# A change to a kernel

A Trainium2 kernel in raw Bass. Each change is traced through the code before it is run; then its result is given, and at the end why.

## The inputs

The reference program's inputs, by name, type and shape:

~~~text
L0_attn_x: float32 [2, 1024, 128]
L0_attn_W_q: float32 [128, 128]
L0_attn_W_k: float32 [128, 128]
L0_attn_W_v: float32 [128, 128]
L0_attn_W_o: float32 [128, 128]
L0_ffn_ln_gamma: float32 [128]
L0_ffn_ln_beta: float32 [128]
L0_ffn_fc1_q: int32 [128, 512]
L0_ffn_fc1_scales: float32 [1, 512]
L0_ffn_fc1_bias: float32 [512]
L0_ffn_fc2_q: int32 [512, 128]
L0_ffn_fc2_scales: float32 [4, 128]
L0_ffn_fc2_bias: float32 [128]
L1_attn_ln_gamma: float32 [128]
L1_attn_ln_beta: float32 [128]
L1_attn_Wq: float32 [128, 128]
L1_attn_bq: float32 [128]
L1_attn_Wk: float32 [128, 128]
L1_attn_bk: float32 [128]
L1_attn_Wv: float32 [128, 128]
L1_attn_bv: float32 [128]
L1_attn_Wo: float32 [128, 128]
L1_attn_bo: float32 [128]
L1_attn_mu: float32 [1, 1, 1, 1]
L1_ffn_w_gate: int32 [384, 128]
L1_ffn_w_up: int32 [384, 128]
L1_ffn_w_down: int32 [128, 384]
L2_attn_norm1_g: float32 [128]
L2_attn_norm1_b: float32 [128]
L2_attn_qkv_w: float32 [384, 128]
L2_attn_proj_w: float32 [128, 128]
L2_attn_proj_b: float32 [128]
L2_attn_norm2_g: float32 [128]
L2_attn_norm2_b: float32 [128]
L2_attn_fc1_w: float32 [512, 128]
L2_attn_fc1_b: float32 [512]
L2_attn_fc2_w: float32 [128, 512]
L2_attn_fc2_b: float32 [128]
L2_ffn_gate_w: float32 [16, 128]
L2_ffn_gate_bias: float32 [16]
L2_ffn_gate_proj: float32 [16, 176, 128]
L2_ffn_up_proj: float32 [16, 176, 128]
L2_ffn_down_proj: float32 [16, 128, 176]
L2_ffn_shared_gate_w: float32 [352, 128]
L2_ffn_shared_up_w: float32 [352, 128]
L2_ffn_shared_down_w: float32 [128, 352]
L3_attn_Wq: float32 [128, 128]
L3_attn_bq: float32 [128]
L3_attn_Wk: float32 [128, 128]
L3_attn_bk: float32 [128]
L3_attn_Wv: float32 [128, 128]
L3_attn_bv: float32 [128]
L3_attn_Wo: float32 [128, 128]
L3_attn_bo: float32 [128]
L3_ffn_Wr: float32 [128, 8]
L3_ffn_br: float32 [8]
L3_ffn_W1: float32 [8, 128, 512]
L3_ffn_b1: float32 [8, 512]
L3_ffn_W2: float32 [8, 512, 128]
L3_ffn_b2: float32 [8, 128]
~~~

## The kernel

This version passes the check below. Parts that the changes do not touch are left out, as marked.

~~~python
import concourse.bass as bass
from concourse import mybir
from contextlib import ExitStack
F32 = mybir.dt.float32
BF16 = mybir.dt.bfloat16
I32 = mybir.dt.int32
ALU = mybir.AluOpType
ACT = mybir.ActivationFunctionType
AX = mybir.AxisListType
P = 128
D = 128
B = 2
S = 1024
TOK = B * S
NT = TOK // P
CH = 512
NC = TOK // CH
TPC = CH // P
H = 16
HD = D // H
HG = 4
NG = B * H // HG
KT = S // P
QH = S // CH
VC = 16
TERMS = 6
ROWS = TERMS * HD
SHIFT = 3
Q_PART = (0, 0, 0, 1, 1, 2)
K_PART = (0, 1, 2, 0, 1, 0)
BF16_BIG = 0xF180
BF16_ONE = 0x3F80
SCORE_SCALE = float(HD) ** -0.5
EPS = 1e-5
# ... lines 35 to 39 left out
COLS = dict(g0=0, b0=1, s1=2, fb1=6, g1=10, bb1=11, bq1=12, bk1=13, mu=14, g2a=15, b2a=16,
            g2b=17, b2b=18, fb2=19, bq3=23, bk3=24, eb1=25, eb2=57)
NCOLS = 65
RW = dict(fc2b=0, bv1=128, bo1=256, pb2=384, fc2b2=512, bkv3=640, bo3=896)
NROWS = 1024
WM = dict(q0=0, qs0=1, k0=2, ks0=3, v0=4, o0=5, q1=6, k1=7, v1=8, o1=9, q2=10, kv2=11, p2=13,
          q3=14, kv3=15, o3=17)
NW = 18
def sandwich(nc, x, w, cols, rows, rope, fc1q, fc2q, s2row, l1int, l2fc, r2w, r2b, moe2, moe2sel,
             r3w, r3b, moe3a, moe3b, consts, out, only=None):
    def on(n):
        return only is None or n == only
    ctx = ExitStack()
    with ctx:
        def sb(name, shape, dt=F32):
            return ctx.enter_context(nc.sbuf_tensor(name, shape, dt))
        def sem(name):
            return ctx.enter_context(nc.semaphore(name))
        X = sb("X", [P, TOK])
        XH = sb("XH", [P, TOK])
        XN = sb("XN", [P, TOK])
        hT = sb("hT", [P, TOK])
        ARENA = sb("ARENA", [P, 32768])
        QS = [sb(f"QS{i}", [P, 2, S], BF16) for i in range(2)]
        KZ = [sb("KZ0", [P, HG, S], BF16)[:, :, :], hT[:, :].bitcast(BF16).rearrange("p (h n) -> p h n", h=HG)]
        Vg = [sb(f"Vg{i}", [P, KT, HG, VC]) for i in range(2)]
        OS = sb("OS", [P, CH])
        NM = [sb(f"NM{i}", [P, HG * KT]) for i in range(2)]
        NR = sb("NR", [P, HG * KT])
        NB = [sb(f"NB{i}", [P, SHIFT, HG * KT], BF16) for i in range(2)]
        MT = sb("MT", [SHIFT * HG * KT, P], BF16)
        R4 = sb("R4", [P, TPC, HG])
        NMU = sb("NMU", [P, 1])
        W = sb("W", [P, NW, D])
        C = sb("C", [P, NCOLS])
        RWS = sb("RWS", [1, NROWS])
# ... lines 76 to 80 left out
        STY, STX = sb("STY", [P, NT * 6]), sb("STX", [P, NT * 6])
        MVY, MVX = sb("MVY", [P, NT, 2]), sb("MVX", [P, NT, 2])
        SDY, SDX, SDK = sb("SDY", [P, NT]), sb("SDX", [P, NT]), sb("SDK", [P, NT])
        RSY, RSX, RSK = sb("RSY", [P, NT]), sb("RSX", [P, NT]), sb("RSK", [P, NT])
        NBY, NBX = sb("NBY", [P, NT]), sb("NBX", [P, NT])
        ZERO = sb("ZERO", [P, 32])
        EPSC = sb("EPSC", [P, 3])
        PS = ctx.enter_context(nc.psum_tensor("PS", [P, 8 * CH], F32))
        def bank(i, a=0, b=CH):
            return PS[:, i * CH + a:i * CH + b]
        Yp = PS[:, 4 * CH:8 * CH]
        Vall = XH
        AT = XN
        def tile(buf, t):
            if isinstance(t, int):
                return buf[:, t * D:(t + 1) * D]
            return buf[:, bass.ds(t * D, D)]
        def chunk(buf, c):
            if isinstance(c, int):
                return buf[:, c * CH:(c + 1) * CH]
            return buf[:, bass.ds(c * CH, CH)]
        def col(name, n=0):
            return C[:, COLS[name] + n:COLS[name] + n + 1]
        def arena(at, n):
            return ARENA[:, at:at + n]
        PB = [arena(2048 * i, 2048).rearrange("p (h q) -> p h q", h=HG) for i in range(3)]
        COS = arena(6144, S)
        SIN = arena(6144 + S, S)
        PARTS = ARENA[:, 24576:24576 + 6144].bitcast(BF16).rearrange("p (m t n) -> p m t n", m=2, t=3)
        TA = arena(14336, CH)
        TB = arena(14336 + CH, CH)
        QF = [arena(30720, CH), arena(30720 + CH, CH)]
        qx = nc.dram_tensor("qx", (B * H, ROWS + SHIFT, S), BF16, kind="Internal").ap()
        kx = nc.dram_tensor("kx", (B * H, ROWS, S), BF16, kind="Internal").ap()
        mx = nc.dram_tensor("mx", (2, SHIFT * HG * KT, P), BF16, kind="Internal").ap()
# ... lines 116 to 135 left out
            def __init__(self, eng, s):
                self.eng, self.s, self.n = eng, s, 0
            def mark(self, ins):
                ins.then_inc(self.s, 1)
                self.n += 1
            def wait(self):
                self.eng.wait_ge(self.s, self.n)
            def link(self, ins):
                self.mark(ins)
                self.wait()
        class Edge:
            def __init__(self, y=None, y0=0, y_at=4, add=None, inner=False, turn=True, eps2=None,
                         keep=False, scale=1.0, bias=None):
                self.y, self.y0, self.y_at, self.add, self.inner = y, y0, y_at, add, inner
                self.turn, self.eps2, self.keep, self.scale, self.bias = turn, eps2, keep, scale, bias
                self.norm_y = y is not None and not inner
                self.n_y, self.n_x = n_edge
                n_edge[0] += NC * self.norm_y
                n_edge[1] += NC * turn
            def stream(self):
                return XH if self.inner else X
        def dve_stats(dve, own, st, mv, src, c):
            for t in range(c * TPC, c * TPC + TPC):
                ins = dve.bn_stats(st[:, t * 6:t * 6 + 6], src(t))
            own.link(ins)
            for t in range(c * TPC, c * TPC + TPC):
                ins = dve.bn_aggr(mv[:, t, :], st[:, t * 6:t * 6 + 6])
            return ins
        def dve_scales(dve, own, mv, sd, rs, nb, c):
            k = slice(c * TPC, c * TPC + TPC)
            own.link(dve.reciprocal(rs[:, k], sd[:, k]))
            return dve.scalar_tensor_tensor(out=nb[:, k], in0=mv[:, k, 0], scalar=-1.0, in1=rs[:, k],
                                            op0=ALU.mult, op1=ALU.mult)
        def dve_edge(dve, own, e):
            def y_stats(c):
                dve.wait_ge(e.y, e.y0 + c + 1)
                if e.add is not None:
                    own.link(dve.scalar_tensor_tensor(out=chunk(XH, c), in0=bank(e.y_at + c), scalar=e.add,
                                                      in1=chunk(XH, c), op0=ALU.mult, op1=ALU.add))
                src = (lambda t: tile(XH, t)) if e.add is not None else (lambda t: tile(Yp, t))
                dve_stats(dve, own, STY, MVY, src, c).then_inc(y_var, 1)
            def y_scales(c):
                dve.wait_ge(y_root, e.n_y + c + 1)
                dve_scales(dve, own, MVY, SDY, RSY, NBY, c).then_inc(y_scale, 1)
            def x_stats(c):
                if e.norm_y:
                    dve.wait_ge(y_norm, e.n_y + c + 1)
                    own.link(dve.tensor_tensor(chunk(X, c), chunk(X, c), chunk(XN, c), ALU.add))
                elif e.inner:
                    dve.wait_ge(e.y, e.y0 + c + 1)
                    own.link(dve.tensor_tensor(chunk(XH, c), chunk(XH, c), bank(e.y_at + c), ALU.add))
                else:
                    dve.wait_ge(x_in[c], 16)
                if e.turn:
                    dve_stats(dve, own, STX, MVX, lambda t: tile(e.stream(), t), c).then_inc(x_var, 1)
            def x_scales(c):
                dve.wait_ge(x_root, e.n_x + c + 1)
                dve_scales(dve, own, MVX, SDX, RSX, NBX, c).then_inc(x_scale, 1)
# ... lines 194 to 209 left out
            def root(sd, mv, c, bias, scale=1.0):
                k = slice(c * TPC, c * TPC + TPC)
                return act.activation(sd[:, k], mv[:, k, 1], ACT.Sqrt, bias=bias, scale=scale)
            def apply(src, rs, nb, c):
                for t in range(c * TPC, c * TPC + TPC):
                    ins = act.activation(tile(XN, t), tile(src, t), ACT.Identity, scale=rs[:, t:t + 1],
                                         bias=nb[:, t:t + 1])
                return ins
            def y_roots(c):
                act.wait_ge(y_var, e.n_y + c + 1)
                root(SDY, MVY, c, EPSC[:, 0:1]).then_inc(y_root, 1)
            def y_apply(c):
                act.wait_ge(y_scale, e.n_y + c + 1)
                apply(Yp if e.add is None else XH, RSY, NBY, c).then_inc(y_norm, 1)
            def x_roots(c):
                act.wait_ge(x_var, e.n_x + c + 1)
                if e.keep:
                    root(SDK, MVX, c, EPSC[:, 0:1])
                if e.eps2 is None:
                    ins = root(SDX, MVX, c, EPSC[:, 0:1])
                else:
                    ins = root(SDX, MVX, c, EPSC[:, e.eps2:e.eps2 + 1], 1.0 + EPS2[e.eps2])
                ins.then_inc(x_root, 1)
            def x_apply(c):
                act.wait_ge(x_scale, e.n_x + c + 1)
                apply(e.stream(), RSX, NBX, c).then_inc(xn_ready, 1)
            def turned(c):
                act.wait_ge(xt_ready, e.n_x + c + 1)
                if e.bias is None:
                    ins = act.activation(chunk(hT, c), bank(c), ACT.Copy)
                else:
                    ins = act.activation(chunk(hT, c), bank(c), ACT.Identity, scale=e.scale, bias=e.bias)
                ins.then_inc(h_ready, 1)
# ... lines 243 to 254 left out
        def pe_edge(pe, e):
            if e.turn:
                for c in range(NC):
                    pe.wait_ge(xn_ready, e.n_x + c + 1)
                    for t in range(c * TPC, c * TPC + TPC):
                        ins = pe.transpose(PS[:, t * D:(t + 1) * D], tile(XN, t), ident[:, :])
                    ins.then_inc(xt_ready, 1)
        A = {}
        BASE = 1
        def sems(L, names):
            for nm in names.split():
                A[L, nm] = sem(f"L{L}_{nm}")
        COMMON = "proj qf rope pads1 part0 res part1 part2 vt vall q_wr ld0 ld1 vg o_sb ot ot_free aT aTs "
        sems(0, COMMON + "a_mm a_red b_mm b_exp pv nm nmt mt m_wr m_ld0 m_ld1")
        sems(1, COMMON + "s_mm s_act mul pv")
        def group_rows(t, g, hh):
            v = t.rearrange("(g p x) r n -> g x r p n", p=2, x=2)
            if isinstance(g, int):
                return v[g, hh]
            return v[bass.ds(g, 1), hh].rearrange("g r p n -> (g r) p n")
        def gcols(buf, g, a, b):
            if isinstance(g, int):
                return buf[:, g * 256 + a:g * 256 + b]
            return buf[:, bass.ds(g * 256 + a, b - a)]
        def group_place(g, qh):
            v = AT[:, :].rearrange("p (b a i g e) -> p b a g i e", b=B, a=QH, i=TPC, g=HG)
            if isinstance(g, int):
                w = v[:, g // HG, qh, g % HG]
            else:
                w = v[:, bass.ds(g // HG, 1), qh, bass.ds(g % HG, 1)].rearrange("p b g i e -> p (b g i) e")
            return w.rearrange("p i (h d) -> p i h d", h=HG)
        def pe_values(pe, L, n_h, vbias):
            pe.wait_ge(h_ready, n_h)
            if vbias is not None:
                pe.wait_ge(cbase, NBASE)
            for t in range(NT):
                dst = PS[:, 4 * CH + t * D:4 * CH + (t + 1) * D]
                ins = pe.matmul(dst, tile(hT, t), W[:, WM[f"v{L}"], :], start=True, stop=vbias is None)
                if vbias is not None:
                    ins = pe.matmul(dst, ones1[:, :], RWS[:, vbias:vbias + D], start=False, stop=True)
                if t % TPC == TPC - 1:
                    ins.then_inc(A[L, "vt"], 1)
        def act_values(act, L):
            dst = Vall[:, :].rearrange("p (b g k e) -> p b g k e", b=B, g=HG, k=KT)
            for c in range(NC):
                act.wait_ge(A[L, "vt"], c + 1)
                k0 = (c % QH) * TPC
                act.activation(dst[:, c // QH, :, k0:k0 + TPC, :],
                               bank(4 + c).rearrange("p (k g e) -> p g k e", k=TPC, g=HG), ACT.Copy)\
                   .then_inc(A[L, "vall"], 1)
        def pool_group_values(pool, L, g, par):
            pool.tensor_copy(Vg[par][:, :, :, 0:HD],
                             gcols(Vall, g, 0, 256).rearrange("p (k h d) -> p k h d", k=KT, h=HG))\
                .then_inc(A[L, "vg"], 1)
        def pe_project(pe, L, mats):
            for c in range(NC):
                if c == 1:
                    pe.wait_ge(A[L, "vall"], NC)
                if c >= 2:
                    pe.wait_ge(A[L, "qf"], 2 * (c - 1))
                for m, name in enumerate(mats):
                    ins = pe.matmul(bank(4 * (c % 2) + m), W[:, WM[name], :], chunk(hT, c),
                                    start=True, stop=True)
                ins.then_inc(A[L, "proj"], 1)
# ... lines 319 to 332 left out
        def act_split_one(act, L, i):
            c, m = divmod(i, 2)
            dst = PARTS[:, m, :, c * CH:(c + 1) * CH]
            act.wait_ge(A[L, "qf"], i + 1)
            act.activation(dst[:, 0], QF[m], ACT.Copy).then_inc(A[L, "part0"], 1)
            act.wait_ge(A[L, "res"], i + 1)
            act.activation(dst[:, 1], QF[m], ACT.Copy).then_inc(A[L, "part1"], 1)
        def act_split(act, L):
            for i in range(2 * NC):
                act_split_one(act, L, i)
        def act_bias_split(act, L):
            for i in range(2 * NC):
                c, m = divmod(i, 2)
                act.wait_ge(A[L, "proj"], c + 1)
                if i >= 2:
                    act.wait_ge(A[L, "part2"], i - 1)
                act.activation(QF[m], bank(4 * (c % 2) + m), ACT.Identity,
                               bias=col(("bq1", "bk1")[m])).then_inc(A[L, "qf"], 1)
                act_split_one(act, L, i)
        def pool_split(pool, L):
            for i in range(2 * NC):
                c, m = divmod(i, 2)
                dst = PARTS[:, m, :, c * CH:(c + 1) * CH]
                pool.wait_ge(A[L, "part0"], i + 1)
                pool.tensor_tensor(QF[m], QF[m], dst[:, 0], ALU.subtract).then_inc(A[L, "res"], 1)
                pool.wait_ge(A[L, "res"], i + 1)
                pool.wait_ge(A[L, "part1"], i + 1)
                pool.tensor_tensor(dst[:, 2], QF[m], dst[:, 1], ALU.subtract)\
                    .then_inc(A[L, "part2"], 1)
        def sp_stack(sp, L, b):
            sp.wait_ge(A[L, "part2"], 2 * QH * (b + 1))
            for m, (dst, parts) in enumerate(((qx, Q_PART), (kx, K_PART))):
                for t, part in enumerate(parts):
                    sp.dma_start(dst[b * H:(b + 1) * H, t * HD:(t + 1) * HD, :],
                                 PARTS[:, m, part, b * S:(b + 1) * S]).then_inc(A[L, "q_wr"], 16)
            sp.wait_ge(A[L, "q_wr"], 16 * 2 * TERMS * (b + 1))
        def sp_stacks(sp, L):
            sp_stack(sp, L, 0)
            sp_load_group(sp, L, 0, 0)
            sp_stack(sp, L, 1)
            sp.wait_ge(A[L, "pads1"], 4)
        def sp_load_group(sp, L, g, par):
            for hh in range(2):
                keys = KZ[par].rearrange("r (p x) n -> r x p n", x=2)[:, hh]
                for dst, rows, src in ((QS[par], ROWS + SHIFT, qx), (keys, ROWS, kx)):
                    sp.dma_start(dst[64 * hh:64 * hh + rows, :, :], group_rows(src, g, hh))\
                      .then_inc(A[L, f"ld{par}"], 16)
        LD = 64
        def pool_key_pads(pool, keys, ready):
            keys = keys.rearrange("r (p x) n -> r x p n", x=2)
            for hh in range(2):
                other = 64 - 64 * hh
                pool.memset(keys[other:other + 64, hh], 0.0).then_inc(ready, 1)
                pool.wait_ge(ready, 2 * hh + 1)
                pool.memset(keys[64 * hh + 32:64 * hh + 64, hh], 1.0).then_inc(ready, 1)
                pool.wait_ge(ready, 2 * hh + 2)
        def act_out(act, L, g, qh, pv):
            act.wait_ge(A[L, "pv"], pv)
            act.wait_ge(A[L, "ot"], BASE + QH * g + qh)
            act.activation(OS[:, :], bank(6), ACT.Copy).then_inc(A[L, "o_sb"], 1)
        def pe_out(pe, L, g, qh):
            pe.wait_ge(A[L, "o_sb"], BASE + QH * g + qh + 1)
            pe.wait_ge(A[L, "ot_free"], BASE + QH * g + qh)
            for i in range(TPC):
                ins = pe.transpose(bank(7, i * P, i * P + P), OS[:, i * P:i * P + P], ident[:, :])
            ins.then_inc(A[L, "ot"], 1)
        def dve_out(dve, own, L, g, qh):
            dve.wait_ge(A[L, "ot"], BASE + QH * g + qh + 1)
            v = bank(7).rearrange("p (i h e) -> p i h e", i=TPC, h=HG)
            dve.reciprocal(R4[:, :, :], v[:, :, :, HD]).then_inc(A[L, "rope"], 1)
            rope0 = 2 * NC if L == 0 else 0
            dve.wait_ge(A[L, "rope"], rope0 + QH * g + qh + 1)
            dve.tensor_tensor(group_place(g, qh),
                              v[:, :, :, 0:HD], R4[:, :, :].unsqueeze(3).broadcast_to([P, TPC, HG, HD]),
                              ALU.mult).then_inc(A[L, "ot_free"], 1)
        def pe_attention_end(pe, L, out_w, bias):
            pe.wait_ge(A[L, "ot_free"], BASE + QH * NG)
            for t in range(NT):
                ins = pe.transpose(PS[:, t * D:(t + 1) * D], tile(AT, t), ident[:, :])
                if t % TPC == TPC - 1:
                    ins.then_inc(A[L, "aT"], 1)
            for t in range(NT):
                if t % TPC == 0:
                    pe.wait_ge(A[L, "aTs"], t // TPC + 1)
                pe_y(pe, t, [(tile(hT, t), W[:, WM[out_w], :])], bias)
        def pe_y(pe, t, pairs, bias, at=4 * CH, ready=None):
            dst = PS[:, at + t * D:at + (t + 1) * D]
            for n, (a, b) in enumerate(pairs):
                ins = pe.matmul(dst, a, b, start=n == 0, stop=bias is None and n == len(pairs) - 1)
            if bias is not None:
                ins = pe.matmul(dst, ones1[:, :], RWS[:, bias:bias + D], start=False, stop=True)
            if t % TPC == TPC - 1:
                ins.then_inc(ready or y_ready, 1)
        def act_attention_end(act, L):
            for c in range(NC):
                act.wait_ge(A[L, "aT"], c + 1)
                act.activation(chunk(hT, c), bank(c), ACT.Copy).then_inc(A[L, "aTs"], 1)
        STEPS = [(0, kt) for kt in range(TPC)] + [(1, kt) for kt in (0, 4, 5, 6, 7, 1, 2, 3)]
        NSTEP = len(STEPS)
        NU = HG * KT
        EXP0, PV0 = 1, 2
        UNITS = [0, 4, 4, 4, 4, 4, 4, 4, 4, 0, 0, 0]
        UNIT0 = [sum(UNITS[:s]) for s in range(NSTEP + 1)]
        TURN_MAX = 10
        TURN0 = 6
        def operands(par, h):
            return QS[par][:, h // 2, :], KZ[par][:, h, :]
        def pe_max_unit(pe, g, par, u):
            h, qt = divmod(u, KT)
            q, k = operands(par, h)
            at = (u % 2) * 2 * CH
            n = (qt + 1) * P
            if not (isinstance(g, int) and g == 0 and u < 2):
                pe.wait_ge(A[0, "a_red"], NU * g + u - 1)
            for lo in range(0, n, CH):
                hi = min(n, lo + CH)
                diag = lo <= qt * P < hi
                ins = pe.matmul(PS[:, at + lo:at + hi], q[:, qt * P:qt * P + P], k[:, lo:hi],
                                start=True, stop=not diag)
                if diag:
                    ins = pe.matmul(PS[:, at + qt * P:at + qt * P + P], identb[:, :], maskA[:, :],
                                    start=False, stop=True)
            ins.then_inc(A[0, "a_mm"], 1)
        def dve_max_unit(dve, g, par, u):
            h, qt = divmod(u, KT)
            at = (u % 2) * 2 * CH
            dve.wait_ge(A[0, "a_mm"], NU * g + u + 1)
            dve.tensor_reduce(out=NM[par][:, u:u + 1], in_=PS[:, at:at + (qt + 1) * P], axis=AX.X,
                              op=ALU.max, negate=True).then_inc(A[0, "a_red"], 1)
        def dve_max_parts(dve, g, par):
            dve.wait_ge(A[0, "a_red"], NU * g + NU)
            dve.tensor_copy(NB[par][:, 0], NM[par][:, :]).then_inc(A[0, "nm"], 1)
            dve.wait_ge(A[0, "nm"], 4 * g + 1)
            dve.tensor_tensor(NR[:, :], NM[par][:, :], NB[par][:, 0], ALU.subtract).then_inc(A[0, "nm"], 1)
            dve.wait_ge(A[0, "nm"], 4 * g + 2)
            dve.tensor_copy(NB[par][:, 1], NR[:, :]).then_inc(A[0, "nm"], 1)
            dve.wait_ge(A[0, "nm"], 4 * g + 3)
            dve.tensor_tensor(NB[par][:, 2], NR[:, :], NB[par][:, 1], ALU.subtract).then_inc(A[0, "nm"], 1)
        NROW = SHIFT * NU
        def pe_max_turn(pe, g, par, outs):
            pe.wait_ge(A[0, "nm"], 4 * g + 4)
            if outs is not None:
                pe.wait_ge(A[0, "ot_free"], BASE + outs)
            pe.transpose(bank(7).bitcast(BF16)[0:NROW, 0:P], NB[par][:, :, :].rearrange("p t n -> p (t n)"),
                         identb[:, :]).then_inc(A[0, "nmt"], 1)
        def act_max_rows(act, g):
            act.wait_ge(A[0, "nmt"], g + 1)
            act.wait_ge(A[0, "m_wr"], BASE + 16 * g)
            act.activation(MT[:, :], bank(7).bitcast(BF16)[0:NROW, 0:P], ACT.Copy)\
               .then_inc(A[0, "mt"], 1)
        def sp_max_rows(sp, g, par):
            sp.wait_ge(A[0, "mt"], g + 1)
            sp.dma_start(mx[par], MT[:, :]).then_inc(A[0, "m_wr"], 16)
            sp.wait_ge(A[0, "m_wr"], BASE + 16 * g + 16)
            v = mx[par].rearrange("(t p x k) q -> x t p (k q)", t=SHIFT, p=2, x=2)
            for hh in range(2):
                sp.dma_start(QS[par][64 * hh + ROWS:64 * hh + ROWS + SHIFT, :, :], v[hh])\
                  .then_inc(A[0, f"m_ld{par}"], 16)
        def pe_scores(pe, g, par, s, heads):
            qh, kt = STEPS[s]
            q0 = max(0, kt * P - qh * CH)
            for h in heads:
                q, k = operands(par, h)
                pe.wait_ge(A[0, "b_exp"], HG * NSTEP * g + HG * s + h - 1 + EXP0)
                diag = kt // TPC == qh
                ins = pe.matmul(bank(4 + h % 2, q0), k[:, kt * P:kt * P + P],
                                q[:, qh * CH + q0:qh * CH + CH], start=True, stop=not diag)
                if diag:
                    ins = pe.matmul(bank(4 + h % 2, q0, q0 + P), identb[:, :], maskB[:, :],
                                    start=False, stop=True)
                ins.then_inc(A[0, "b_mm"], 1)
        def act_weights(act, g, s):
            qh, kt = STEPS[s]
            q0 = max(0, kt * P - qh * CH)
            act.wait_ge(A[0, "pv"], NSTEP * g + s - 2 + PV0)
            for h in range(HG):
                act.wait_ge(A[0, "b_mm"], BASE + HG * NSTEP * g + HG * s + h + 1)
                act.activation(PB[s % 3][:, h, q0:CH], bank(4 + h % 2, q0), ACT.Exp, scale=SCORE_SCALE)\
                   .then_inc(A[0, "b_exp"], 1)
        def pe_weighted(pe, g, par, s):
            qh, kt = STEPS[s]
            q0 = max(0, kt * P - qh * CH)
            pe.wait_ge(A[0, "b_exp"], HG * (NSTEP * g + s + 1) + EXP0)
            if kt == 0:
                pe.wait_ge(A[0, "o_sb"], BASE + QH * g + qh)
                pe.wait_ge(A[0, "vg"], g + 1)
            last = s + 1 in HALF
            for h in range(HG):
                ins = pe.matmul(PS[32 * h:32 * h + VC, 6 * CH + q0:7 * CH], Vg[par][:, kt, h, :],
                                PB[s % 3][:, h, q0:CH], start=kt == 0, stop=last)
            ins.then_inc(A[0, "pv"], 1)
        HALF = [TPC, NSTEP]
        def pe_causal(pe, g, par, i, more):
            pe.wait_ge(A[0, f"m_ld{par}"], 32 * (i + 1))
            for s in range(NSTEP):
                units = list(range(UNIT0[s], UNIT0[s + 1])) if more else []
                if units and units[0] == 0:
                    pe.wait_ge(A[0, f"ld{1 - par}"], LD * (i + 1 + par))
                def unit():
                    if units:
                        pe_max_unit(pe, g + 1, 1 - par, units.pop(0))
                if more and s == TURN_MAX:
                    pe_max_turn(pe, g + 1, 1 - par, QH * g + 1)
                pe_scores(pe, g, par, s, (0, 1))
                unit()
                pe_scores(pe, g, par, s, (2,))
                unit()
                pe_scores(pe, g, par, s, (3,))
                if s:
                    pe_weighted(pe, g, par, s - 1)
                if s == TURN0:
                    pe_out(pe, 0, g, 0)
                while units:
                    unit()
            pe_weighted(pe, g, par, NSTEP - 1)
            if more:
                pe.wait_ge(A[0, "mt"], g + 2)
            pe_out(pe, 0, g, 1)
        def dve_causal(dve, own, g, par, more):
            for s in range(NSTEP):
                if s == TURN0:
                    dve_out(dve, own, 0, g, 0)
                if more:
                    for u in range(UNIT0[s], UNIT0[s + 1]):
                        dve_max_unit(dve, g + 1, 1 - par, u)
            if more:
                dve_max_parts(dve, g + 1, 1 - par)
            dve_out(dve, own, 0, g, 1)
        def act_causal(act, g, more):
            for s in range(NSTEP):
                act_weights(act, g, s)
                if s == TURN0 - 1:
                    act_out(act, 0, g, 0, NSTEP * g + HALF[0] + PV0)
                if more and s == TURN_MAX - 1:
                    act_max_rows(act, g + 1)
            act_out(act, 0, g, 1, NSTEP * g + HALF[1] + PV0)
        def sp_causal(sp, g, par):
            sp.wait_ge(A[0, "b_mm"], BASE + HG * NSTEP * g)
            sp_load_group(sp, 0, g + 1, 1 - par)
            sp_max_rows(sp, g + 1, 1 - par)
        def pool_causal(pool, g, par):
            pool.wait_ge(A[0, "pv"], NSTEP * g + PV0)
            pool_group_values(pool, 0, g + 1, 1 - par)
        def over_groups(eng, step):
            with eng.Fori(0, NG // 2 - 1) as i:
                step(2 * i, 0, i, True)
                step(2 * i + 1, 1, i, True)
            step(NG - 2, 0, NG // 2 - 1, True)
            step(NG - 1, 1, NG // 2 - 1, False)
        NW2 = QH * KT
        NUP = 2 * KT
        NU2 = 4 * NUP
        RING = 8
        LAG = 3
        PV2, MUL2 = KT, RING
        EX = arena(0, NUP * 2 * CH).rearrange("p (k h q) -> p k h q", k=KT, h=HG)
        GR = [arena(NUP * 2 * CH + 2 * CH * i, 2 * CH) for i in range(RING)]
        def unit_no(qh, second, j):
            return NUP * (2 * qh + second) + j
        def pe_pair(pe, g, par, qh, second, j):
            kt, p = divmod(j, 2)
            v = unit_no(qh, second, j)
            at = (v % 3) * 2 * CH
            pe.wait_ge(A[1, "s_act"], NU2 * g + 1 + (v - 2 if v >= 3 else 0))
            for hh in range(2):
                q, k = operands(par, 2 * p + hh)
                ins = pe.matmul(PS[:, at + hh * CH:at + (hh + 1) * CH], k[:, kt * P:kt * P + P],
                                q[:, qh * CH:(qh + 1) * CH], start=True, stop=True)
            ins.then_inc(A[1, "s_mm"], 1)
        def pe_weighted2(pe, g, par, qh, kt):
            pe.wait_ge(A[1, "mul"], MUL2 + 2 * (NW2 * g + KT * qh + kt) + 2)
            if kt == 0:
                pe.wait_ge(A[1, "o_sb"], BASE + QH * g + qh)
                pe.wait_ge(A[1, "vg"], g + 1)
            for h in range(HG):
                ins = pe.matmul(PS[32 * h:32 * h + VC, 6 * CH:7 * CH], Vg[par][:, kt, h, :],
                                EX[:, kt, h, :], start=kt == 0, stop=kt == KT - 1)
            ins.then_inc(A[1, "pv"], 1)
        def pe_first_pass(pe, g, par, qh, last=None):
            for s in range(KT):
                pe_pair(pe, g, par, qh, 0, 2 * s)
                pe_pair(pe, g, par, qh, 0, 2 * s + 1)
                if last and 1 <= s <= LAG:
                    pe_weighted2(pe, *last, KT - LAG + s - 1)
                if last and s == LAG + 2:
                    pe_out(pe, 1, last[0], last[2])
        def pe_second_pass(pe, g, par, qh):
            for s in range(KT):
                pe_pair(pe, g, par, qh, 1, 2 * s)
                pe_pair(pe, g, par, qh, 1, 2 * s + 1)
                if s >= LAG:
                    pe_weighted2(pe, g, par, qh, s - LAG)
        def pe_gated(pe, g, par, i, more):
            pe_second_pass(pe, g, par, 0)
            pe_first_pass(pe, g, par, 1, (g, par, 0))
            pe_second_pass(pe, g, par, 1)
            if more:
                pe.wait_ge(A[1, f"ld{1 - par}"], LD * (i + 1 + par))
                pe_first_pass(pe, g + 1, 1 - par, 0, (g, par, 1))
            else:
                for kt in range(KT - LAG, KT):
                    pe_weighted2(pe, g, par, 1, kt)
                pe_out(pe, 1, g, 1)
        def unit_weights(j):
            kt, p = divmod(j, 2)
            return EX[:, kt, 2 * p:2 * p + 2, :].rearrange("p h q -> p (h q)")
        def act_factor(act, dst, v, exp):
            src = PS[:, (v % 3) * 2 * CH:(v % 3) * 2 * CH + 2 * CH]
            if exp:
                ins = act.activation(dst, src, ACT.Exp, scale=SCORE_SCALE)
            else:
                ins = act.activation(dst, src, ACT.Sigmoid, scale=SCORE_SCALE, bias=NMU[:, :])
            ins.then_inc(A[1, "s_act"], 1)
        def act_first_pass(act, g, qh, last=None):
            for j in range(NUP):
                v = unit_no(qh, 0, j)
                act.wait_ge(A[1, "s_mm"], NU2 * g + v + 1)
                if j % 2 == 0:
                    act.wait_ge(A[1, "pv"], PV2 + NW2 * g + KT * (qh - 1) + j // 2 + 1)
                act_factor(act, unit_weights(j), v, qh == 0)
                if last and j == 2 * (LAG + 1) + 1:
                    act_out(act, 1, *last, PV2 + NW2 * last[0] + KT * (last[1] + 1))
        def act_second_pass(act, g, qh):
            for j in range(NUP):
                v = unit_no(qh, 1, j)
                act.wait_ge(A[1, "s_mm"], NU2 * g + v + 1)
                act.wait_ge(A[1, "mul"], MUL2 + 2 * NW2 * g + NUP * qh + j - RING + 1)
                act_factor(act, GR[j % RING], v, qh == 1)
        def act_gated(act, g, more):
            act_second_pass(act, g, 0)
            act_first_pass(act, g, 1, (g, 0))
            act_second_pass(act, g, 1)
            if more:
                act_first_pass(act, g + 1, 0, (g, 1))
            else:
                act_out(act, 1, g, 1, PV2 + NW2 * g + NW2)
        def dve_gated(dve, own, g):
            for qh in range(QH):
                for j in range(NUP):
                    dve.wait_ge(A[1, "s_act"], NU2 * g + unit_no(qh, 1, j) + 2)
                    w = unit_weights(j)
                    dve.tensor_tensor(w, w, GR[j % RING], ALU.mult).then_inc(A[1, "mul"], 1)
                dve_out(dve, own, 1, g, qh)
        FQ1 = arena(16384, 512).bitcast(I32)
        FQ2 = arena(16896, 512).bitcast(I32)
        FW1 = arena(17408, 512)
        FW2 = arena(17920, 512)
        FS2 = arena(18432, 512)
        HID0 = [arena(19456 + 2048 * i, 2048).rearrange("p (m n) -> p m n", n=CH) for i in range(2)]
        HID4 = [arena(23552 + 2048 * i, 2048).rearrange("p (m n) -> p m n", n=CH) for i in range(2)]
        LI = arena(0, 1152).bitcast(I32)
        LF = arena(1152, 1152)
        L2A = arena(2304, 512)
        L2B = arena(2816, 512)
        R2W = arena(3328, E2)
        R2B = arena(3344, E2)
        R3W = arena(3360, E3)
        R3B = arena(3368, E3)
        HEADM = arena(3376, H)
        BLOCKM = arena(3392, D)
        MG = arena(3584, R2 * P)
        MU = arena(6784, R2 * P)
        MD = arena(9984, R2 * P)
        SEL2 = ARENA[:, 13184:14784].bitcast(BF16)
        M3A = arena(14784, E3 * F3)
        M3B = arena(18880, E3 * F3)
        SEL3 = ARENA[:, 22976:23488].bitcast(BF16)
        WORK = 23552
        def work(at, n):
            return arena(WORK + at, n)
        f0_in = sem("f0_in")
        N_LATE = (1, 3, 4, 3)
        late_in = [sem(f"late_in{i}") for i in range(4)]
        def late(eng, upto):
            for part in range(upto + 1):
                eng.wait_ge(late_in[part], 16 * N_LATE[part])
        def sp_late(sp):
            if on(2):
                sp.wait_ge(A[1, "pv"], NW2 * NG + PV2)
            for part, loads in enumerate((
                    ((LI, l1int),),
                    ((arena(2304, 1024), l2fc), (arena(3328, 48), r2w), (arena(3376, H + D), r2b)),
                    ((MG, moe2[0]), (MU, moe2[1]), (MD, moe2[2]), (SEL2[0:51, :], moe2sel.bitcast(BF16))),
                    ((M3A, moe3a), (M3B, moe3b), (SEL3[0:3 * E3, :], r3w.bitcast(BF16))))):
                for dst, src in loads:
                    sp.dma_start(dst, src).then_inc(late_in[part], 16)
            late(sp, 3)
        YB = {n: NC * sum(1 for m in range(n) if on(m)) for n in range(9)}
        def ffn_sems(n):
            for nm in ("f_w", "f_mm", "f_act"):
                A[n, nm] = sem(f"S{n}_{nm}")
        ffn_sems(1)
        ffn_sems(4)
        def pe_ffn(pe, n, n_h, w1, w2, hid, bias):
            pe.wait_ge(h_ready, n_h)
            def down(c):
                pe.wait_ge(A[n, "f_act"], 4 * c + 4)
                for i in range(TPC):
                    pe_y(pe, TPC * c + i, [(hid[c % 2][:, m, i * P:i * P + P], w2[:, m * D:m * D + D])
                                           for m in range(4)], bias)
            for c in range(NC):
                for m in range(4):
                    if c:
                        pe.wait_ge(A[n, "f_act"], 4 * (c - 1) + m + 1)
                    pe.matmul(bank(m), w1[:, m * P:m * P + P], chunk(hT, c), start=True, stop=True)\
                      .then_inc(A[n, "f_mm"], 1)
                if c:
                    down(c - 1)
            down(NC - 1)
        def act_ffn(act, n, hid, func, scale, bias):
            for c in range(NC):
                if c >= 2:
                    act.wait_ge(y_ready, YB[n] + c - 1)
                for m in range(4):
                    act.wait_ge(A[n, "f_mm"], 4 * c + m + 1)
                    act.activation(hid[c % 2][:, m, :], bank(m), func, bias=bias(m),
                                   scale=scale(m) if scale else 1.0).then_inc(A[n, "f_act"], 1)
        def dve_dequant0(dve):
            dve.wait_ge(f0_in, 48)
            dve.tensor_scalar(FW1, FQ1, 128.0, None, ALU.subtract)
            dve.scalar_tensor_tensor(out=FW2, in0=FQ2, scalar=128.0, in1=FS2, op0=ALU.subtract,
                                     op1=ALU.mult).then_inc(A[1, "f_w"], 1)
        for nm in ("w", "mm", "sg", "mul"):
            A[3, nm] = sem(f"S3_{nm}")
        M3 = 3
        HID3 = [work(1536 * i, 1536).rearrange("p (m n) -> p m n", n=CH) for i in range(2)]
        SG3 = [work(3072 + 512 * i, 512) for i in range(2)]
        def pe_glu(pe, n_h):
            pe.wait_ge(h_ready, n_h)
            pe.wait_ge(A[3, "w"], 1)
            def down(c):
                pe.wait_ge(A[3, "mul"], M3 * c + M3)
                for i in range(TPC):
                    pe_y(pe, TPC * c + i, [(HID3[c % 2][:, m, i * P:i * P + P],
                                            LF[:, 768 + m * D:768 + m * D + D]) for m in range(M3)], None)
# ... lines 768 to 778 left out
        def act_glu(act):
            for n in range(M3 * NC):
                act.wait_ge(A[3, "mm"], n + 1)
                if n >= 2:
                    act.wait_ge(A[3, "mul"], n - 1)
                act.activation(SG3[n % 2], bank(n % 2), ACT.Silu).then_inc(A[3, "sg"], 1)
        def dve_glu(dve):
            for n in range(M3 * NC):
                c, m = divmod(n, M3)
                dve.wait_ge(A[3, "sg"], n + 1)
                if m == 0 and c >= 2:
                    dve.wait_ge(y_ready, YB[3] + c - 1)
                dve.tensor_tensor(HID3[c % 2][:, m, :], SG3[n % 2], bank(2 + n % 2), ALU.mult)\
                   .then_inc(A[3, "mul"], 1)
        NJ = NC + NT // 2
        T1 = [work(512 * i, 512) for i in range(2)]
        T2 = [work(1024 + 512 * i, 512) for i in range(2)]
        QFT = work(2048, TOK)
        KF = work(4096, TOK)
        VF = work(6144, NT * 130).rearrange("p (t e) -> p t e", e=130)
        KVB = [work(8224 + 144 * i, 144) for i in range(2)]
        RD = work(8512, 32)
# ... lines 801 to 803 left out
        def job_view(j, v=0):
            if j < NC:
                return bank(j)
            return bank(4 + (j - NC) % 4).rearrange("p (t e) -> p t e", t=2)[:, :, v * D:v * D + D]
        def as_job(j, buf):
            return buf if j < NC else buf[:, 0:2 * D].rearrange("p (t e) -> p t e", t=2)
# ... lines 810 to 833 left out
        def act_linear(act, n, bias):
            for j in range(NJ):
                act.wait_ge(A[n, "mm"], j + 1)
                if j >= 2:
                    act.wait_ge(A[n, "feat"], j - 1)
                kw = dict(bias=bias) if bias is not None and j < NC else {}
                act.activation(as_job(j, T1[j % 2]), job_view(j), ACT.Exp, **kw)
                act.activation(as_job(j, T2[j % 2]), job_view(j), ACT.Relu, **kw).then_inc(A[n, "exp"], 1)
                if j >= NC:
                    i = j - NC
                    act.activation(VF[:, 2 * i:2 * i + 2, 0:D], job_view(j, 1), ACT.Copy)\
                       .then_inc(A[n, "vf"], 1)
# ... lines 846 to 881 left out
        def act_linear_norm(act, n):
            for c in range(NC):
                act.wait_ge(A[n, "aT"], c + 1)
                act.activation(chunk(hT, c), bank(4 + c), ACT.Copy).then_inc(A[n, "aTs"], 1)
# ... lines 886 to 898 left out
        def pe_linear_plain(pe, n, out_w, bias):
            pe.wait_ge(A[n, "kvb"], B)
            for c in range(NC):
                if c >= 2:
                    pe.wait_ge(A[n, "aTs"], c - 1)
                pe.matmul(bank(2 + c % 2), KVB[c // QH][:, 0:D], chunk(QFT, c), start=True, stop=True)\
                  .then_inc(A[n, "aT"], 1)
            for t in range(NT):
                if t % TPC == 0:
                    pe.wait_ge(A[n, "aTs"], t // TPC + 1)
                pe_y(pe, t, [(tile(hT, t), W[:, out_w, :])], bias)
        def act_linear_plain(act, n):
            for c in range(NC):
                act.wait_ge(A[n, "aT"], c + 1)
                act.activation(chunk(hT, c), bank(2 + c % 2), ACT.Copy).then_inc(A[n, "aTs"], 1)
# ... lines 914 to 932 left out
        def dve_bf16_parts(dve, own, src, dst, rest, e):
            own.link(dve.tensor_copy(dst[:, :, 0, 0:e], src))
            own.link(dve.tensor_tensor(rest, src, dst[:, :, 0, 0:e], ALU.subtract))
            own.link(dve.tensor_copy(dst[:, :, 1, 0:e], rest))
            return dve.tensor_tensor(dst[:, :, 2, 0:e], rest, dst[:, :, 1, 0:e], ALU.subtract)
        def grid(at, e):
            return work(at, NT * e).rearrange("p (t e) -> p t e", e=e)
# ... lines 940 to 943 left out
        CWT = ARENA[:, WORK + 7680:WORK + 8704].bitcast(BF16)
        CWB7 = ARENA[:, WORK + 7168:WORK + 7168 + 192].bitcast(BF16).rearrange("p (t c e) -> p t c e", c=3, e=E3)
        SC5 = grid(5120, E2)
        def pe_logits(pe, n, n_h, w, e):
            pe.wait_ge(h_ready, n_h)
            for t in range(NT):
                ins = pe.matmul(bank(6, t * e, t * e + e), tile(hT, t), w, start=True, stop=True)
            ins.then_inc(A[n, "lg"], 1)
        def pe_turn_weights(pe, n, cwb, rows):
            pe.wait_ge(A[n, "cw"], 1)
            for t in range(NT):
                v = PS[:, 6 * CH:8 * CH].bitcast(BF16)
                ins = pe.transpose(v[0:rows, t * P:t * P + P], cwb[:, t].rearrange("p c e -> p (c e)"),
                                   identb[:, :])
            ins.then_inc(A[n, "cwT"], 1)
        def act_turn_weights(act, n, rows):
            act.wait_ge(A[n, "cwT"], 1)
            for k in range(2):
                ins = act.activation(CWT[0:rows, k * S:k * S + S], bank(6 + k).bitcast(BF16)[0:rows, :], ACT.Copy)
            ins.then_inc(A[n, "cwTs"], 1)
        def dve_route5(dve, own):
            g4 = lambda at: work(at, NT * 4)
            SF, SEL, TMP = grid(5376, E2), grid(5632, E2), grid(5888, E2)
            U1, U2, U3 = grid(6144, E2), grid(6400, E2), grid(6656, E2)
            BEST = work(6912, NT * 8).rearrange("p (t e) -> p t e", e=8)
            GS, GR = work(7040, NT * 4), work(7104, NT * 4)
# ... lines 970 to 1012 left out
        def before(c, r, n):
            return BASE + n * c + (r - 1 if r >= 2 else 0)
        def pe_moe5(pe):
            pe.wait_ge(A[5, "cwTs"], 1)
            def down(c, r):
                pe.wait_ge(A[5, "h"], BASE + R2 * c + r + 1)
                if r == 0:
                    pe.wait_ge(A[5, "ot"], BASE + c)
                pe.matmul(bank(6), MD[:, r * D:r * D + D], HD5[r % 2], start=r == 0, stop=r == R2 - 1)\
                  .then_inc(A[5, "dm"], 1)
# ... lines 1023 to 1036 left out
        def pe_turn_y(pe, src):
            for t in range(NT):
                ins = pe.transpose(PS[:, 4 * CH + t * D:4 * CH + t * D + D], tile(src, t), ident[:, :])
                if t % TPC == TPC - 1:
                    ins.then_inc(y_ready, 1)
        def act_moe5(act):
            with act.Fori(0, NC) as c:
                for r in range(R2):
                    act.wait_ge(A[5, "gm"], R2 * c + r + 1)
                    act.wait_ge(A[5, "t"], before(c, r, R2))
                    act.activation(SG5[r % 2], bank(r % 2), ACT.Silu).then_inc(A[5, "sg"], 1)
                act.wait_ge(A[5, "dm"], BASE + R2 * c + R2)
                act.activation(chunk(OT5, c), bank(6), ACT.Copy).then_inc(A[5, "ot"], 1)
        def dve_moe5(dve):
            with dve.Fori(0, NC) as c:
                for r in range(R2):
                    dve.wait_ge(A[5, "sg"], R2 * c + r + 1)
                    dve.wait_ge(A[5, "um"], R2 * c + r + 1)
                    dve.wait_ge(A[5, "h"], before(c, r, R2))
                    dve.tensor_tensor(TM5[r % 2], SG5[r % 2], bank(4 + r % 2), ALU.mult)\
                       .then_inc(A[5, "t"], 1)
                    dve.wait_ge(A[5, "t"], BASE + R2 * c + r + 1)
                    dve.wait_ge(A[5, "dm"], before(c, r, R2))
                    dve.tensor_tensor(HD5[r % 2], TM5[r % 2], bank(2 + r % 2), ALU.mult)\
                       .then_inc(A[5, "h"], 1)
# ... lines 1062 to 1071 left out
        def dve_route7(dve, own):
            SC, SEL = grid(3072, E3), grid(3200, E3)
            U1, U2, U3 = grid(3328, E3), grid(3456, E3), grid(3584, E3)
            BEST = grid(3712, E3)
            MXS = grid(3840, 2)
# ... lines 1077 to 1095 left out
        def act_route7(act):
            for i in range(2):
                act.wait_ge(A[7, "sc"], i + 1)
                act.activation(work(3072, NT * E3), work(3072, NT * E3), ACT.Exp).then_inc(A[7, "sc2"], 1)
        def pe_moe7(pe):
            pe.wait_ge(A[7, "cwTs"], 1)
            def second(c, m):
                e, k = divmod(m, 4)
                pe.wait_ge(A[7, "ge"], BASE + M7 * c + m + 1)
                if k == 0:
                    pe.wait_ge(A[7, "ye"], before(c, e, E3))
                pe.matmul(bank(4 + e % 2), M3B[:, m * D:m * D + D], HG7[m % 4], start=k == 0, stop=k == 3)\
                  .then_inc(A[7, "w2"], 1)
# ... lines 1109 to 1125 left out
            def out(c, e):
                act.wait_ge(A[7, "w2"], BASE + M7 * c + 4 * e + 4)
                act.wait_ge(A[7, "cb"], before(c, e, E3))
                act.activation(YE7[e % 2], bank(4 + e % 2), ACT.Identity, bias=col("eb2", e))\
                   .then_inc(A[7, "ye"], 1)
# ... lines 1131 to 1165 left out
        def y_of(n):
            if n == 0 or not on(n - 1):
                return {}
            return dict(y=y_ready, y0=YB[n - 1], add={1: 0.5, 4: 1.0}.get(n - 1))
        NEXT = {1: dict(eps2=1, keep=True, scale=col("g0"), bias=col("b0")),
# ... lines 1171 to 1180 left out
        NBASE = 3
# ... lines 1182 to 1210 left out
                def load_next(g, par, i, more):
                    if more:
                        sp.wait_ge(A[1, "pv"], NW2 * g + PV2)
                        sp_load_group(sp, 1, g + 1, 1 - par)
# ... lines 1215 to 1249 left out
                def values_next(g, par, i, more, L=L):
                    if more:
                        n = NSTEP * g + PV0 if L == 0 else NW2 * g + PV2
                        pool.wait_ge(A[L, "pv"], n)
                        pool_group_values(pool, L, g + 1, 1 - par)
# ... lines 1255 to 1438 left out
_OUTS = [((B, S, D), "float32")]
def layout(inputs):
# ... lines 1441 to 1443 left out
    T = lambda a: a.T
# ... lines 1445 to 1501 left out
ORDER = ["x", "w", "cols", "rows", "rope", "fc1q", "fc2q", "s2row", "l1int", "l2fc", "r2w", "r2b", "moe2",
         "moe2sel", "r3w", "r3b", "moe3a", "moe3b", "consts"]
def kernel(**inputs):
# ... lines 1505 to 1511 left out
    for name in ORDER:
# ... lines 1513 to 1517 left out
        args.append(nc.dram_tensor(f"in_{name}", a.shape, _mybir.dt.from_np(a.dtype), kind="ExternalInput").ap())
    for i, (shape, dtype) in enumerate(_OUTS):
        dt = _mybir.dt.from_np(_np.dtype(dtype))
        args.append(nc.dram_tensor(f"out_{i}", shape, dt, kind="ExternalOutput").ap())
# ... lines 1522 to 1525 left out
~~~

## The check

Each version is built for the chip and then run in the instruction-level simulator with its race detector on. The run must end, and the outputs must be finite and agree with the reference within bounds. A version can fail by a data race, a semaphore race, a deadlock, NaN or inf, wrong values, a read of memory that it has not written, or a refusal by the build. The simulator fills memory that was never written with NaN and refuses most reads of bytes that still belong to an earlier tile.

## Change 1, to the kernel above

~~~diff
--- before.py
+++ after.py
@@ -535,11 +535,10 @@
                     pe_max_turn(pe, g + 1, 1 - par, QH * g + 1)
                 pe_scores(pe, g, par, s, (0, 1))
                 unit()
-                pe_scores(pe, g, par, s, (2,))
-                unit()
-                pe_scores(pe, g, par, s, (3,))
                 if s:
                     pe_weighted(pe, g, par, s - 1)
+                unit()
+                pe_scores(pe, g, par, s, (2, 3))
                 if s == TURN0:
                     pe_out(pe, 0, g, 0)
                 while units:
~~~

### Trace

1. The single hunk, in `pe_causal`, reorders the TensorE stream of one step. Before: scores (0,1), unit, scores (2), unit, scores (3), `pe_weighted(s-1)`. After: scores (0,1), unit, `pe_weighted(s-1)`, unit, scores (2,3). No instruction is added or removed. Touched: banks 4 and 5 (scores), bank 6 (weighted sum), banks 0 to 3 (max units), `QS`, `KZ`, `identb`, `maskA`, `maskB`, `PB`, `Vg`, and the semaphores `b_exp`, `b_mm`, `pv`, `o_sb`, `vg`, `a_red`, `a_mm`.

2. Counts. Each step still makes four `b_mm` increments in the order h = 0..3, and one `pv` increment for s ≥ 1. Max units are popped in the same order. The starting values (`EXP0` = 1, `PV0` = 2, `BASE` = 1) are set in lines left out; the waits are read with these offsets.

3. Can the earlier `pe_weighted(s-1)` wait on something TensorE issues later? It waits `b_exp >= HG * (NSTEP * g + s + 1) + EXP0`, called with s-1, so 4·(12g+s)+1: the four exps of step s-1. Those need the scores of step s-1, all issued. They also need `pv >= NSTEP * g + s - 2 + PV0` for step s-1, which is 12g+s-1, or 12g+s-3 weighted calls: up to `pe_weighted(s-4)`, issued long before. For g=0, s=1 the wait is 5, met by the exps of step 0. For g=7, s=11 it is 4·95+1 = 381, the exps through step 10. No cycle arises here.

4. Banks 4 and 5. `pe_scores` waits `HG*NSTEP*g + HG*s + h - 1 + EXP0`. For g=0, s=1, h=2 that is 6, five exps, the fifth being step 1, h=0, the last reader of bank 4. For h=3 it is 7, six exps, step 1, h=1, bank 5. Each wait stays inside the head loop, so calling (2, 3) together keeps both. Those exps need `b_mm` from scores (0,1), issued earlier, and `pv >= 12g+s`, which means `pe_weighted(s-3)`.

5. `PB` ring. The exp of step s writes `PB[s % 3]`, last read by `pe_weighted(s-3)`, and the `pv` wait of step 4 guards it. `pe_weighted(s-1)` reads `PB[(s-1) % 3]` while ScalarE writes `PB[s % 3]`, a different slot. At a group boundary, step 0 of g+1 waits 12g+12, ten calls of group g, through step 9, the last reader of `PB[0]`.

6. The `o_sb` wait at `kt == 0`, steps 0 and 4. `pe_weighted(4)` now runs in step 5 before scores (2,3) and waits `o_sb >= BASE + QH*g + 1`, from `act_out(act, 0, g, 0, ...)`. When does ScalarE issue that? `act_causal` has `act_weights(act, g, s)` and then `if s == TURN0 - 1: act_out(...)`. With `TURN0 = 6` this is s == 5, after all four exps of step 5.

7. Following it for g=0. TensorE in step 5 issues scores (0,1), one unit, then `pe_weighted(pe, 0, 0, 4)`. `STEPS[4] = (1, 0)`, so `qh` = 1, `kt` = 0, and it waits `o_sb >= 1 + 0 + 1 = 2`. The semaphore stands at `BASE` = 1, as no `act_out` has run. The offset agrees with `pe_out`, which waits `BASE + QH*g + qh + 1` = 2 for the first `act_out`, and with `pe_weighted(0)`, whose wait of 1 must pass with none.

8. ScalarE in `act_weights(act, 0, 5)` runs h=0 and h=1, then waits `b_mm >= BASE + HG*s + h + 1` = 1+20+2+1 = 24 for h=2. TensorE has issued 20 + 2 = 22 score increments, so `b_mm` = 23. The next comes from `pe_scores(pe, g, par, s, (2, 3))`, which stands behind the blocked `pe_weighted(4)`. `act_out` stands behind the blocked h=2 wait, and it is the only printed incrementer of `o_sb`. TensorE waits on ScalarE and ScalarE waits on TensorE. In the old order all four scores of step 5 preceded `pe_weighted(4)`, so ScalarE could reach `act_out`.

9. Anything failing earlier? `pe_weighted(0)` in step 1 waits `o_sb >= 1` and `vg >= 1`, both independent of scores (2,3). Max units wait `a_red >= NU*g + u - 1` from VectorE, whose `dve_max_unit` needs only `a_mm`; `dve_out` at s == 6 lies past the stall. Bank 6 is written only by TensorE in steps 1 to 4 and read by ScalarE only in `act_out`, never reached. Every access keeps its own wait, so no race is opened before step 5.

10. Weighing. Steps 3 to 5 and 9 close. The cycle in steps 7 and 8 holds on every schedule and is met in group 0, step 5 of the first causal attention. The forecast is a deadlock: TensorE at `o_sb >= 2`, ScalarE at `b_mm >= 24`.

Verdict before the run: it deadlocks (chance of passing: 2 in 100).

### Result

The version deadlocked.

~~~text
DeadlockException: Deadlock detected!
simulate(): machine quiescent with 7 timeline(s) still parked — deadlock:
  Core 0: PE waits for ACT, ACT waits for PE.
  The program has branches, so an instruction said to be still to come may never run.
  Core 0: PE is stuck at I-994 (EventSemaphore, just before kernel.py:521): L0_o_sb (Sem140) is 1 and must be >= 2. ACT I-5698 (Activation, kernel.py:392) would add 1, but comes 5 instructions after I-5685, where ACT is stuck; 7 more instructions would add to it.
  Core 0: ACT is stuck at I-5685 (Activation, kernel.py:510): L0_b_mm (Sem147) is 23 and must be >= 24. PE I-732 (Matmult, kernel.py:501) adds 1 on each pass of its loop, and PE is stuck in that loop at I-994; 191 more instructions would add to it.
  Core 0: PL is stuck at I-11675 (FusedRegOps, just before kernel.py:306): L0_pv (Sem149) is 6 and must be >= 14. PE I-788 (Matmult, kernel.py:521) adds 1 on each pass of its loop, and PE is stuck in that loop at I-994; 47 more instructions would add to it.
  Core 0: DVE is stuck at I-9021 (TensorReduce, kernel.py:460): L0_a_mm (Sem145) is 49 and must be >= 50. PE I-769 (Matmult, kernel.py:453) adds 1 on each pass of its loop, and PE is stuck in that loop at I-994; 95 more instructions would add to it.
  Core 0: SP is stuck at I-146 (DMACopy, kernel.py:485): L0_mt (Sem152) is 1 and must be >= 2. ACT I-5783 (Activation, kernel.py:481) would add 1, but comes 43 instructions after I-5685, where ACT is stuck; 2 more instructions would add to it.
~~~

## Trying a fix

Trace steps 6 to 8 hold: PE sits at `L0_o_sb` 1 against 2, ACT at `L0_b_mm` 23 against 24. The repair must place `act_out` for half 0 before step 5's exps; the four weighted sums it counts, steps 0 to 3, are all issued by TensorE step 4.

~~~diff
--- before.py
+++ after.py
@@ -561,5 +561,5 @@
             for s in range(NSTEP):
                 act_weights(act, g, s)
-                if s == TURN0 - 1:
+                if s == TURN0 - 2:
                     act_out(act, 0, g, 0, NSTEP * g + HALF[0] + PV0)
                 if more and s == TURN_MAX - 1:
~~~

ScalarE now copies bank 6 after step 4's exps, waiting for the `pv` of `pe_weighted(3)`, which precedes scores (2, 3) in TensorE step 4. `pe_weighted(4)` then finds `o_sb` raised. The `ot` wait needs only the previous group's `pe_out`, so `OS` stays guarded. No count changes. At step 6 two max units still precede `pe_out`, as before. The remaining risk is an ordering in left-out lines, which seems small. Chance of passing: 95 in 100.

The patched version passed the check.

The run confirms that the `o_sb` cycle is gone and that the checked run ends with outputs that agree with the reference; the patched version was not run on a chip. The patch cures the fault and keeps the whole change. The `pv` wait of the moved `act_out` adds no new order to step 5's exps: they wait for step 5's scores, which stand behind `pe_weighted(3)` in the TensorE stream. They do now stand behind the copy of bank 6. The try's "must" is too strict. Another repair, by the printed code and not run, is in `pe_causal`, keeping only the `kt == 0` call of step 5 behind scores (2, 3).

## Why change 1 failed

The rule comes from the code: each engine runs its waits in stream order, so an increment behind a blocked wait does not come until that wait is met, and when two engines each wait for an increment behind the other's blocked wait, neither ever comes. In the passing kernel all four scores of step 5 preceded `pe_weighted(4)`, which let ScalarE finish that step's exps and reach `act_out`.

A chip would hang too (not run): the Trainium skill, "Debugging Trainium Hangs", names unsatisfiable semaphore waits as a cause of hangs.

The trace in hindsight. Steps 6 to 8 decided it and hold: they tied the `o_sb` wait at `kt == 0` to the place of `act_out` in `act_causal`, and they gave both stuck waits as the message prints them. Step 2 rested on left-out lines for the starting values. The message agrees with them for three semaphores: `o_sb` = 1, `b_mm` = 1 + 22, and `pv` = 2 + 4 = 6. `a_mm` = 32 + 16 + 1 = 49 confirms the single unit that step 7 placed before the stall. The starting value of `b_exp` is not printed. The pass of the patched version agrees with the other waits that the trace cleared.

To carry over. When a call moves earlier in one engine's stream, list all its waits, including conditional ones such as `if kt == 0`, and find where each increment stands in the other engine's stream. Then check that nothing ahead of that increment waits, directly or through another engine, on an instruction the moved call now precedes.
